# A change to a kernel

A Trainium2 kernel in raw Bass. Each change is traced through the code before it is run; then its result is given, and at the end why.

## The inputs

From the reference program:

~~~python
kernel_name = 'mk_conv_preact_d2_conv_nhwc384_r2_5b3025'
~~~

The reference program's inputs, by name, type and shape:

~~~text
x: float32 [16, 56, 56, 192]
L0_conv_A: float32 [192, 192]
L0_conv_Bm: float32 [192, 192]
L0_conv_Cm: float32 [192, 192]
L0_conv_ln1_w: float32 [192]
L0_conv_ln1_b: float32 [192]
L0_conv_ln2_w: float32 [192]
L0_conv_ln2_b: float32 [192]
L0_conv_W1: float32 [192, 768]
L0_conv_b1: float32 [768]
L0_conv_W2: float32 [768, 192]
L0_conv_b2: float32 [192]
L1_conv_qkv_w: float32 [576, 192]
L1_conv_qkv_b: float32 [576]
L1_conv_proj_w: float32 [192, 192]
L1_conv_proj_b: float32 [192]
L1_conv_rpb_table: float32 [169, 12]
~~~

## The kernel

This version passes the check below. Parts that the changes do not touch are left out, as marked.

~~~python
from contextlib import ExitStack
import numpy as np
import concourse.bass as bass
from concourse import mybir
fp32 = mybir.dt.float32
f32r = mybir.dt.float32r
ALU = mybir.AluOpType
ACT = mybir.ActivationFunctionType
AX = mybir.AxisListType
IMGS, SIDE, C = 16, 56, 192
WS = 7
CELLS = SIDE // WS
WINS = CELLS * CELLS
T = WS * WS
SHIFT = 3
GROUPS, CG = 32, C // 32
HID = 4 * C
# ... lines 18 to 25 stand in the diff
NTOK = TPC * P
FT = HID // P
STEPS = T * CHUNKS
GN_EPS = LN_EPS = 1e-5
UNITS = CELLS * IMGS
SLOT = 64
UP = CELLS // 2
# ... lines 33 to 35 left out
def upto(engine, semaphore, count):
    if isinstance(count, int) and count <= 0:
        return
    engine.wait_ge(semaphore, count)
def build(nc, x, A, Bm, Cm, ln1, ln2, W1, b1, W2, b2,
          qkvT, qkv_b, projT, proj_b, rpb, block_mean, identity, head_masks, onehot, shift_mask, out):
    top = ExitStack()
    def sem(name):
# ... lines 44 to 50 stand in the diff
        blockm = keep("blockm", [P, P])
        neg_half = keep("neg_half", [P, 256])
        acc_x = keep("acc_x", [P, NT, C])
        acc_x2 = keep("acc_x2", [P, NT, C])
        class Split:
            def __init__(self, ctx, name, cols):
                self.parts = [ctx.enter_context(nc.sbuf_tensor(f"{name}_{k}", [P, cols], f32r))
                              for k in ("a_hi", "a_lo", "b_hi", "b_lo")]
            def terms(self, data_hi, data_lo, cols, pick=lambda t: t):
                a_hi, a_lo, b_hi, b_lo = (w[:, cols] for w in self.parts)
                da, db, dl = pick(data_hi[:, 0, :]), pick(data_hi[:, 1, :]), pick(data_lo[:, :])
                return (a_hi, da), (a_hi, dl), (a_lo, da), (b_hi, db), (b_lo, db)
        with ExitStack() as ctx:
            def sb(name, shape, dt=fp32, where=ctx):
                return where.enter_context(nc.sbuf_tensor(name, shape, dt))
            def ps(name, shape, where=ctx):
                return where.enter_context(nc.psum_tensor(name, shape, fp32))
            R1 = sb("R1", [P, NT, C])
            M1 = sb("M1", [P, NT, C])
            W_B, W_A, W_C = (Split(ctx, name, C) for name in ("wB", "wA", "wC"))
# ... lines 71 to 77 left out
            with ExitStack() as pre:
# ... lines 79 to 100 left out
                def _(sp):
                    for k in range(NT):
                        if k >= 2:
                            sp.wait_ge(s_bn, k - 1)
                        sp.dma_start(xs[k % 2][:, :, :], x[k]).then_inc(s_xs[k % 2], 16)
                @block.scalar
                def _(act):
                    for dst, src in ((ident[:, :], identity), (blockm[:, :], block_mean),
# ... lines 109 to 111 left out
                        act.dma_start(dst, src).then_inc(s_w, 16)
                    for raw, src in ((raw_B, Bm), (raw_A, A), (raw_C, Cm), (raw_1, W1)):
                        act.dma_start(raw[:, :, :], src.rearrange("(k p) n -> p k n", p=P)).then_inc(s_w, 16)
# ... lines 115 to 134 left out
                def _(dve):
                    fold = [0]
                    def link(ins):
                        fold[0] += 1
                        ins.then_inc(s_fold, 1)
                        dve.wait_ge(s_fold, fold[0])
# ... lines 141 to 150 left out
                    dve.wait_ge(s_bn, NT)
# ... lines 152 to 166 left out
                    dve.scalar_tensor_tensor(out=gvar[:, :], in0=ps_h[:, 256:512], scalar=0.5,
                                             in1=gshift[:, :], op0=ALU.mult, op1=ALU.subtract).then_inc(s_tab, 1)
# ... lines 169 to 177 left out
                def _(pe):
                    pe.wait_ge(s_w, 16 * WEIGHT_LOADS)
                    rows = (P, CB)
# ... lines 181 to 194 left out
            xn = [sb(f"xn{b}", [P, TPC, C]) for b in range(2)]
# ... lines 196 to 223 left out
            s_t1, s_xh, s_xl = sem("xn_transposed"), sem("xn_hi_ready"), sem("xn_lo_ready")
# ... lines 225 to 246 left out
            def _(sp):
                def slot(t, c):
# ... lines 249 to 254 left out
                    if there(n - 1):
# ... lines 256 to 258 left out
                        sp.wait_ge(s_init, 1)
                        sp.wait_ge(s_x1, n)
                        for q in range(2):
# ... lines 262 to 277 left out
                            for src, dst in parts:
                                sp.dma_start(dst, src).then_inc(s_st[d], 16)
                slots(sp, slot)
                for d in range(2):
                    sp.wait_ge(s_st[d], STORES * T)
            @block.scalar
            def _(act):
# ... lines 285 to 288 left out
                def slot(t, c):
                    n = CHUNKS * t + c
                    if there(n + 1):
# ... lines 292 to 294 left out
                        for k, rows in enumerate((P, CB)):
                            last = act.activation(h_hi[d][0:rows, k, :], ps_h[0:rows, k, :], ACT.Identity,
                                                  bias=hbias[0:rows, k:k + 1])
                        last.then_inc(s_hh, 1)
                    if there(n):
                        for f in range(FT):
# ... lines 301 to 303 left out
                            act.activation(gT[:, f, :], ps_g[:, f % 2, :], ACT.Gelu,
                                           bias=b1f[:, f:f + 1]).then_inc(s_gelu, 1)
                    if there(n + 2):
                        act.wait_ge(s_t1, n + 3)
                        upto(act, s_scan, n + 1)
                        upper_parts(xn_hi[c], ps_h).then_inc(s_xh, 1)
# ... lines 310 to 314 left out
            def _(pool):
# ... lines 316 to 319 left out
                def slot(t, c):
# ... lines 321 to 324 left out
                    if there(n + 1):
# ... lines 326 to 328 left out
                        pool.tensor_tensor(res[d][:, :, :], xt[d][:, :, :],
                                           b2b[:, :].unsqueeze(1).to_broadcast([P, TPC, C]),
                                           ALU.add).then_inc(s_res, 1)
                        pool.wait_ge(s_ve2, n + 2)
                        pool.tensor_tensor(rsb[:, :], veb[:, :], neg_half[:, 0:TPC], ALU.pow).then_inc(s_rs2, 1)
                    if there(n - 1):
# ... lines 335 to 338 left out
                        pool.tensor_tensor(x1sq[:, :, :], x1[d][:, :, :], x1[d][:, :, :], ALU.mult).then_inc(s_sq, 1)
                        a = acc_x[:, TPC * d:TPC * (d + 1), :]
                        pool.tensor_tensor(a, a, x1[d][:, :, :], ALU.add).then_inc(s_acc1, 1)
                        pool.wait_ge(s_sq, n)
                        a = acc_x2[:, TPC * d:TPC * (d + 1), :]
                        pool.tensor_tensor(a, a, x1sq[:, :, :], ALU.add).then_inc(s_acc2, 1)
                slots(pool, slot)
            @block.vector
            def _(dve):
                def lower_parts(hi, lo, full, bias=None):
                    for k, rows, dst in ((0, P, lo[:, :]), (1, CB, hi[CB:P, 1, :])):
                        src, up = full[0:rows, k, :], hi[0:rows, k, :]
# ... lines 351 to 356 left out
                def slot(t, c):
# ... lines 358 to 361 left out
                    if there(n - 1):
# ... lines 363 to 367 left out
                        dve.tensor_tensor(two(x1[d]), tok(ps_o), two(res[d]), ALU.add).then_inc(s_x1, 1)
                    if there(n + 2):
# ... lines 370 to 372 left out
                        dve.tensor_tensor(xn[c][:, :, :], xt[c][:, :, :], R1[:, r, :], ALU.mult).then_inc(s_gs, 1)
                        dve.wait_ge(s_gs, n + 3)
                        dve.tensor_tensor(xn[c][:, :, :], xn[c][:, :, :], M1[:, r, :],
                                          ALU.subtract).then_inc(s_gn, 1)
# ... lines 377 to 386 left out
                        dve.tensor_scalar(vea[:, :], mva[:, :, 1], LN_EPS, None, ALU.add).then_inc(s_ve1, 1)
# ... lines 388 to 392 left out
                    if there(n + 1):
# ... lines 394 to 404 left out
                        dve.tensor_scalar(veb[:, :], mvb[:, :, 1], LN_EPS, None, ALU.add).then_inc(s_ve2, 1)
                        dve.wait_ge(s_res, n + 2)
                        dve.tensor_tensor(two(res[d]), tok(ps_r), two(res[d]), ALU.add).then_inc(s_rsum, 1)
# ... lines 408 to 413 left out
                    if there(n + 2):
                        dve.wait_ge(s_xh, n + 3)
                        lower_parts(xn_hi[c], xn_lo[c], ps_h).then_inc(s_xl, 1)
# ... lines 417 to 421 left out
            def _(pe):
# ... lines 423 to 429 left out
                def slot(t, c):
                    n = CHUNKS * t + c
                    if there(n + 1):
                        d = 1 - c
                        pe.wait_ge(s_xl, n + 2)
                        upto(pe, s_hl, n)
                        for m, rows in enumerate((P, CB)):
                            cols = slice(P * m, P * m + rows)
                            terms = (*W_B.terms(xn_hi[d], xn_lo[d], cols), *W_A.terms(h_hi[d], h_lo[d], cols))
# ... lines 439 to 441 left out
                    if there(n):
                        pe.wait_ge(s_yl, n + 1)
                        for f in range(FT):
                            if f >= 2:
                                pe.wait_ge(s_gelu, FT * n + f - 1)
                            terms = W_1.terms(y_hi, y_lo, slice(P * f, P * (f + 1)))
# ... lines 448 to 450 left out
                    if there(n + 1):
# ... lines 452 to 455 left out
                        for k in range(TPC):
                            terms = W_C.terms(h_hi[d], h_lo[d], slice(0, C), lambda v: v[:, P * k:P * (k + 1)])
# ... lines 458 to 460 left out
                    if there(n + 2):
                        pe.wait_ge(s_xn, n + 3)
                        upto(pe, s_hl, n + 2)
                        transposes(ps_h, xn[c]).then_inc(s_t1, 1)
# ... lines 465 to 472 left out
                    if there(n + 1):
                        pe.wait_ge(s_y, n + 2)
                        upto(pe, s_gelu, FT * n + FT)
                        transposes(ps_g, yb).then_inc(s_t2, 1)
# ... lines 477 to 482 stand in the diff
            def ps(name, shape):
                return ctx.enter_context(nc.psum_tensor(name, shape, fp32))
            NG = NT * GROUPS
            RPB = (2 * WS - 1) ** 2
            hot0, hot1 = sb("hot0", [P, T, P]), sb("hot1", [RPB - P, T, P])
            tab0, tab1 = sb("tab0", [P, HEADS]), sb("tab1", [RPB - P, HEADS])
            mask = sb("mask", [P, 4, T])
# ... lines 490 to 498 stand in the diff
            s_v2, s_p2, s_m2, s_s2 = sem("gn2_steps"), sem("gn2_rstd"), sem("gn2_sums"), sem("gn2_stored")
            s_b2 = sem("bias_gathered")
            block = ctx.enter_context(nc.Block())
            @block.sync
            def _(sp):
# ... lines 504 to 513 stand in the diff
                pool.tensor_tensor(rstd2[:, :], var2[:, :], neg_half[:, :], ALU.pow).then_inc(s_p2, 1)
            @block.tensor
            def _(pe):
                pe.wait_ge(s_v2, 1)
                pe.matmul(ps_m[:, :], blockm[:, :], pm2[:, :, :].rearrange("p a g -> p (a g)"),
                          start=True, stop=True).then_inc(s_m2, 1)
                pe.wait_ge(s_l, 16 * 5)
                for m in range(T):
                    dst = ps_b[:, m // MB, (m % MB) * HEADS:(m % MB + 1) * HEADS]
# ... lines 523 to 535 stand in the diff
                def link(ins):
                    done[0] += 1
                    ins.then_inc(s_v2, 1)
                    dve.wait_ge(s_v2, done[0])
                for k, acc in enumerate((acc_x, acc_x2)):
# ... lines 541 to 543 left out
                dve.wait_ge(s_m2, 1)
# ... lines 545 to 551 left out
                link(dve.tensor_tensor(shift2[:, :], mean2[:, :], rstd2[:, :], ALU.mult))
                link(dve.tensor_scalar(shift2[:, :], shift2[:, :], -1.0, None, ALU.mult))
                for tab, src in ((scale_ch, rstd2), (shift_ch, shift2)):
# ... lines 555 to 562 stand in the diff
                        for b in range(2):
                            m0, m1 = MB * b, min(MB * (b + 1), T)
                            src = ps_b[:, b, 0:(m1 - m0) * HEADS].rearrange("p (m h) -> p h m", h=HEADS)
                            msk = mask[:, 2 * r + k, m0:m1].unsqueeze(1).to_broadcast([P, HEADS, m1 - m0])
# ... lines 567 to 592 stand in the diff
            mx = [sb(f"mx{b}", [P, HEADS]) for b in range(UP)]
# ... lines 594 to 610 stand in the diff
            s_pt, s_ptc = sem("probs_transposed"), sem("probs_copied")
            s_pv, s_o = sem("values_summed"), sem("heads_ready")
            s_pj, s_yo = sem("projected"), sem("unit_out_ready")
            s_rs = sem("unit_residual")
            s_so = [sem(f"unit_stored{b}") for b in range(2)]
            LOADS = 2 + 1
# ... lines 617 to 623 stand in the diff
                    slot(i, 1, 0)
                with engine.Fori(last_row // 2, UNITS // 2 - 1) as i:
# ... lines 626 to 629 left out
            def is_unit(u):
                return not isinstance(u, int) or 0 <= u < UNITS
            def lagged(u, c, p):
# ... lines 633 to 659 stand in the diff
                        sp.wait_ge(s_yo, 2 * u)
                        for w in range(2):
# ... lines 662 to 668 stand in the diff
            @block.gpsimd
# ... lines 670 to 680 stand in the diff
                    e = E[p][:, :, 0:T]
                    pool.tensor_tensor(e, e, ri[p][:, :].unsqueeze(2).to_broadcast([P, HEADS, T]), ALU.mult)\
                        .then_inc(s_nm, 1)
                def slot(i, c, r):
                    u = 2 * i + c
                    for p in range(UP):
# ... lines 687 to 689 left out
                        if is_unit(u) and p == 0:
                            pool.wait_ge(s_xb[c], 16 * LOADS * (i + 1))
                            upto(pool, s_yo, 2 * (u - 1))
# ... lines 693 to 730 stand in the diff
                    for p in range(UP):
                        lu, lc, lp = lagged(u, c, p)
                        k = UP * u + p - 2
                        if is_unit(lu):
# ... lines 735 to 756 stand in the diff
                            act.wait_ge(s_sub, k + 1)
# ... lines 758 to 778 stand in the diff
                    if half == 0:
# ... lines 780 to 786 stand in the diff
                                src)
                    last.then_inc(s_vx, 1)
                def finish(i, c, half):
                    v, d = 2 * i + c - 1, 1 - c
                    dve.wait_ge(s_pj, 2 * v + half + 1)
                    if half == 0:
# ... lines 793 to 799 stand in the diff
                    nxt = is_unit(u + 1)
                    for p in range(UP):
                        pu, pp = (u, p - 1) if p else (u - 1, UP - 1)
                        if is_unit(pu):
                            k = UP * u + p - 1
                            dve.wait_ge(s_ex, k + 1)
                            dve.tensor_reduce(sm[pp][:, :], E[pp][:, :, 0:T], AX.X, ALU.add).then_inc(s_sm, 1)
                            dve.wait_ge(s_sm, k + 1)
# ... lines 808 to 813 stand in the diff
                            tab = bias_tab[r][p // (UP - 1)][:, :, :].rearrange("p (a h) m -> p a (h m)", a=2)
                            dve.scalar_tensor_tensor(out=L[p][:, :, :].rearrange("p (a h) m -> p a (h m)", a=2),
                                                     in0=ps_s[:, :, 0:HEADS // 2 * T], scalar=HD ** -0.5,
                                                     in1=tab, op0=ALU.mult, op1=ALU.add).then_inc(s_lg, 1)
# ... lines 818 to 820 left out
                            dve.tensor_tensor(L[p][:, :, :], L[p][:, :, :],
                                              mx[p][:, :].unsqueeze(2).to_broadcast([P, HEADS, T]),
                                              ALU.subtract).then_inc(s_sub, 1)
                        if nxt and p == 2:
                            spread(i, c, 0)
                        if is_unit(u - 1) and p in (0, 3):
                            finish(i, c, p // 3)
# ... lines 828 to 886 stand in the diff
                def slot(i, c, r):
                    u = 2 * i + c
                    v = u + 1
                    nxt = is_unit(v)
                    for p in range(UP):
                        lu, lc, lp = lagged(u, c, p)
                        if is_unit(lu):
                            k = UP * u + p - 2
# ... lines 895 to 901 stand in the diff
                        if nxt:
# ... lines 903 to 949 stand in the diff
def by_window(a):
    a = np.asarray(a).reshape(NT, 2, CELLS, WS, CELLS, WS, C)
    return np.ascontiguousarray(a.transpose(0, 1, 2, 4, 3, 5, 6).reshape(NT, P, T, C))
def by_column(*vectors, rows):
    return np.ascontiguousarray(np.stack([np.asarray(v).reshape(-1, rows).T for v in vectors], 2))
def from_units(a):
    tok = np.array(cell_tokens())
    row = (WS * (np.arange(CELLS)[:, None] + tok[:, 0]) + tok[:, 2]) % SIDE
    col = (WS * (np.arange(CELLS)[:, None] + tok[:, 1]) + tok[:, 3]) % SIDE
    a = np.asarray(a).reshape(CELLS, IMGS, CELLS, T, C)
    y = np.empty((IMGS, SIDE, SIDE, C), a.dtype)
    y[np.arange(IMGS)[None, :, None, None], row[:, None, None, :], col[None, None, :, :]] = a
    return y
def shape_constants():
# ... lines 964 to 971 stand in the diff
    rel = (yi[:, None] - yi[None, :] + WS - 1) * (2 * WS - 1) + xi[:, None] - xi[None, :] + WS - 1
    onehot = np.zeros(((2 * WS - 1) ** 2, T, P), f)
    for w in range(2):
        onehot[rel.T, np.arange(T)[:, None], SLOT * w + np.arange(T)[None, :]] = 1
# ... lines 976 to 987 left out
def kernel(**inputs):
# ... lines 989 to 992 left out
    arrays = {"x": by_window(inputs["x"])}
    twice = np.r_[0:C, P:C]
    for name in ("W2", "b2"):
        arrays[name] = plain("L0_conv_" + name)
    for name in ("A", "Bm", "Cm", "W1"):
        arrays[name] = np.ascontiguousarray(np.asarray(inputs["L0_conv_" + name])[twice])
# ... lines 999 to 1006 stand in the diff
    arrays.update(shape_constants())
    nc = bacc.Bacc("TRN2", target_bir_lowering=False, num_devices=1)
    args = {n: nc.dram_tensor("in_" + n, a.shape, fp32, kind="ExternalInput").ap() for n, a in arrays.items()}
    out = nc.dram_tensor("out", (UNITS, UP, 2, T, C), fp32, kind="ExternalOutput").ap()
# ... lines 1011 to 1013 left out
~~~

## The check

Each version is built for the chip and then run in the instruction-level simulator with its race detector on. The run must end, and the outputs must be finite and agree with the reference within bounds. A version can fail by a data race, a semaphore race, a deadlock, NaN or inf, wrong values, a read of memory that it has not written, or a refusal by the build. The simulator fills memory that was never written with NaN and refuses most reads of bytes that still belong to an earlier tile.

## Change 1, to the kernel above

~~~diff
--- before.py
+++ after.py
@@ -18,8 +18,7 @@
 HEADS, HD = 12, 16
 P = 128
 CB = C - P
-HALF = C // 2
-PAIRS = HALF // (2 * HD)
+JP = HEADS // 2
 NT = IMGS // 2
 TPC = 4
 CHUNKS = NT // TPC
@@ -44,7 +43,7 @@
         return top.enter_context(nc.semaphore(name))
     with top:
         x1_cells = nc.dram_tensor("x1_cells", [CROW, IMGS, CROW, T, C], fp32).ap()
-        gn2_cols = nc.dram_tensor("gn2_cols", [CELLS, IMGS, HALF, 4], fp32).ap()
+        gn2_rows = nc.dram_tensor("gn2_rows", [IMGS, 2, C], fp32).ap()
         def keep(name, shape):
             return top.enter_context(nc.sbuf_tensor(name, shape, fp32))
         ident = keep("ident", [P, P])
@@ -477,6 +476,7 @@
                 slots(pe, slot)
         bias_tab = [[top.enter_context(nc.sbuf_tensor(f"bias_{r}{k}", [P, HEADS, T], fp32)) for k in range(2)]
                     for r in range(2)]
+        gn_rows = top.enter_context(nc.sbuf_tensor("gn_rows", [P, IMGS, 2 * C], fp32))
         with ExitStack() as ctx:
             def sb(name, shape):
                 return ctx.enter_context(nc.sbuf_tensor(name, shape, fp32))
@@ -490,9 +490,7 @@
             pm2 = sb("pm2", [P, 2, NG])
             mean2, var2, rstd2, shift2 = (sb(f"{w}2", [P, NG]) for w in ("mean", "var", "rstd", "shift"))
             scale_ch, shift_ch = sb("scale_ch", [P, NT, C]), sb("shift_ch", [P, NT, C])
-            gcol = sb("gcol", [HALF, IMGS, 4])
             ps_m = ps("ps_m", [P, 512])
-            ps_c = ps("ps_c", [P, IMGS, 2, 2])
             ps_b = ps("ps_b", [P, 2, 512])
             MB = 512 // HEADS
             s_l = sem("tables_loaded")
@@ -504,10 +502,14 @@
                 for dst, src in ((hot0[:, :, :], onehot[0:P]), (hot1[:, :, :], onehot[P:RPB]),
                                  (tab0[:, :], rpb[0:P]), (tab1[:, :], rpb[P:RPB]), (mask[:, :, :], shift_mask)):
                     sp.dma_start(dst, src).then_inc(s_l, 16)
-                sp.wait_ge(s_v2, 9)
-                for r in range(CELLS):
-                    sp.dma_start(gn2_cols[r].rearrange("i p s -> p i s"), gcol[:, :, :]).then_inc(s_s2, 16)
-                sp.wait_ge(s_s2, 16 * CELLS)
+                sp.wait_ge(s_v2, 8)
+                for q in range(2):
+                    for a, tab in enumerate((scale_ch, shift_ch)):
+                        sp.dma_start(gn2_rows[q:IMGS:2, a, :].unsqueeze(0), tab[WINS * q:WINS * q + 1, :, :]).then_inc(s_s2, 16)
+                sp.wait_ge(s_s2, 16 * 4)
+                sp.dma_start(gn_rows[:, :, :].rearrange("p i c -> p (i c)"),
+                             gn2_rows.rearrange("i a c -> (i a c)").partition_broadcast(P)).then_inc(s_s2, 16)
+                sp.wait_ge(s_s2, 16 * 5)
             @block.gpsimd
             def _(pool):
                 pool.wait_ge(s_v2, 5)
@@ -523,13 +525,6 @@
                     pe.matmul(dst, hot0[:, m, :], tab0[:, :], start=True, stop=False)
                     last = pe.matmul(dst, hot1[:, m, :], tab1[:, :], start=False, stop=True)
                 last.then_inc(s_b2, 1)
-                pe.wait_ge(s_v2, 8)
-                for k in range(NT):
-                    for a, tab in enumerate((scale_ch, shift_ch)):
-                        for h in range(2):
-                            last = pe.matmul(ps_c[0:HALF, 2 * k:2 * k + 2, a, h], tab[:, k, HALF * h:HALF * (h + 1)],
-                                             ident[:, 0:WINS + 1:WINS], start=True, stop=True)
-                last.then_inc(s_m2, 1)
             @block.vector
             def _(dve):
                 done = [0]
@@ -555,8 +550,6 @@
                     last = dve.tensor_copy(tab[:, :, :].rearrange("p k (g e) -> p (k g) e", e=CG),
                                            src[:, :].unsqueeze(2).to_broadcast([P, NG, CG]))
                 link(last)
-                dve.wait_ge(s_m2, 2)
-                link(dve.tensor_copy(gcol[:, :, :], ps_c[0:HALF].rearrange("p i a h -> p i (a h)")))
                 dve.wait_ge(s_b2, 1)
                 for r in range(2):
                     for k in range(2):
@@ -567,26 +560,30 @@
                             last = dve.tensor_tensor(bias_tab[r][k][:, :, m0:m1], src, msk, ALU.add)
                 link(last)
         with ExitStack() as ctx:
-            def sb(name, shape):
-                return ctx.enter_context(nc.sbuf_tensor(name, shape, fp32))
+            def sb(name, shape, dt=fp32):
+                return ctx.enter_context(nc.sbuf_tensor(name, shape, dt))
             def ps(name, shape):
                 return ctx.enter_context(nc.psum_tensor(name, shape, fp32))
             UW = UP * P
             NW = 2 * UP
-            JP = 2 * PAIRS
-            wqkv = sb("wqkv", [HALF, 2, 3 * C])
-            wp = sb("wp", [HALF, 2, C])
-            bqkv = sb("bqkv", [HALF, 3, 2])
-            hm = sb("hm", [HALF, 5])
-            bqm, bkm = sb("bqm", [HALF, 2, PAIRS]), sb("bkm", [HALF, 2, 2])
+            TE = T + T % 2
+            PA = P // (2 * HD)
+            JB = JP // 2
+            W_QKV = Split(ctx, "wqkv", 3 * C)
+            raw = sb("raw_qkv", [P, 2, 3 * C])
+            wp = sb("wp", [P, 2, C])
+            bqkv = sb("bqkv", [P, 5])
+            hm = sb("hm", [P, 2])
+            bkm = sb("bkm", [P, 2, 2])
             pbb = sb("pbb", [P, C])
             xb = [sb(f"xb{b}", [P, UP, C]) for b in range(2)]
-            gnc = [sb(f"gnc{b}", [HALF, 2, 2]) for b in range(2)]
+            gnr = [sb(f"gnr{b}", [P, 2 * C]) for b in range(2)]
+            xn = sb("xn_u", [P, UP, C])
             rs = [sb(f"rs{b}", [P, UP, C]) for b in range(2)]
             yo = [sb(f"yo{b}", [P, UP, C]) for b in range(2)]
-            xT = sb("xT", [HALF, 2, UW])
-            Qm = [sb(f"Qm{b}", [HALF, 2, PAIRS, NW, SLOT]) for b in range(2)]
-            Kp = [sb(f"Kp{b}", [HALF, 2, 2, NW, T]) for b in range(2)]
+            x_hi, x_lo = sb("x_hi", [P, 2, UW], f32r), sb("x_lo", [P, UW], f32r)
+            Qm = [sb(f"Qm{b}", [P, JP, NW, SLOT]) for b in range(2)]
+            Kp = [sb(f"Kp{b}", [P, 2, 2, NW, T]) for b in range(2)]
             Vx = [sb(f"Vx{b}", [P, NW, JP, 2 * HD]) for b in range(2)]
             L = [sb(f"L{b}", [P, HEADS, T]) for b in range(UP)]
             E = [sb(f"E{b}", [P, HEADS, SLOT]) for b in range(UP)]
@@ -594,17 +591,21 @@
             sm = [sb(f"sm{b}", [P, HEADS]) for b in range(UP)]
             ri = [sb(f"ri{b}", [P, HEADS]) for b in range(UP)]
             PT = [sb(f"PT{b}", [P, JP, P]) for b in range(2)]
-            oT = [[sb(f"oT{b}{p}", [HALF, 2, 2, SLOT]) for p in range(UP)] for b in range(2)]
+            oT = [[sb(f"oT{b}{p}", [P, 2, 2, SLOT]) for p in range(UP)] for b in range(2)]
             ps_s = ps("ps_s", [P, 2, 512])
             ps_t = ps("ps_t", [P, 2, 512])
             ps_v = [ps(f"ps_v{b}", [P, 512]) for b in range(2)]
-            ps_w = [ps(f"ps_w{b}", [P, 512]) for b in range(2)]
+            TURN, OUT0, QK, VAL, OUT1 = 0, 2, 3, 6, 8
+            banks = [ps(f"ps_w{b}", [P, 512]) for b in range(2)]
+            def ps_w(task, c):
+                return banks[(task + c) % 2]
             s_w3, s_i3 = sem("attention_weights_loaded"), sem("attention_init")
             s_pad = sem("attention_pads_set")
             s_xb = [sem(f"unit_loaded{b}") for b in range(2)]
-            s_tx, s_xT = sem("unit_transposed"), sem("unit_normed")
-            s_q, s_qm = sem("q_summed"), sem("q_masked")
-            s_k, s_kp = sem("k_summed"), sem("k_masked")
+            s_ns, s_nx = sem("unit_scaled"), sem("unit_normed")
+            s_tx, s_xh, s_xl = sem("unit_transposed"), sem("unit_upper_parts"), sem("unit_lower_parts")
+            s_ws3 = sem("attention_weights_upper_parts")
+            s_qk, s_qkm = sem("queries_keys_summed"), sem("queries_keys_masked")
             s_v, s_vx = sem("v_summed"), sem("v_spread")
             s_sc, s_lg, s_mx, s_sub = sem("scores_summed"), sem("logits"), sem("row_maxima"), sem("maxima_off")
             s_ex, s_sm, s_ri, s_nm = sem("exponentials"), sem("row_sums"), sem("row_reciprocals"), sem("probabilities")
@@ -617,7 +618,7 @@
             block = ctx.enter_context(nc.Block())
             def units(engine, slot):
                 last_row = IMGS * (CELLS - 1)
-                for u in range(-1, 4):
+                for u in range(-2, 4):
                     slot(u // 2, u % 2, 0)
                 with engine.Fori(2, last_row // 2) as i:
                     slot(i, 0, 0)
@@ -633,27 +634,25 @@
                 return (u, c, p - 2) if p >= 2 else (u - 1, 1 - c, p + 2)
             @block.sync
             def _(sp):
-                for dst, src in ((wqkv[:, :, :], qkvT.rearrange("(h p) n -> p h n", h=2)),
-                                 (wp[:, :, :], projT.rearrange("(h p) n -> p h n", h=2)),
-                                 (bqkv[:, :, :], qkv_b),
+                for dst, src in ((raw[:, :, :], qkvT.rearrange("(k p) n -> p k n", p=P)),
+                                 (wp[:, 0, :], projT[0:P]), (wp[0:CB, 1, :], projT[P:C]),
+                                 (bqkv[:, :], qkv_b),
                                  (hm[:, :], head_masks), (pbb[:, :], proj_b.partition_broadcast(P))):
                     sp.dma_start(dst, src).then_inc(s_w3, 16)
                 sp.wait_ge(s_pad, 1)
                 x1_rows = x1_cells.rearrange("r k w t c -> (r k) w t c")
-                cols = gn2_cols.rearrange("r k p s -> (r k) p s")
                 def load(i, c):
                     u = 2 * i + c
                     for w in range(2):
                         src = x1_rows[bass.ds(u + IMGS, 1), w + 1:w + 2 * UP:2, :, :].rearrange("u w t c -> (u t) w c")
                         sp.dma_start(xb[c][SLOT * w:SLOT * w + T, :, :], src).then_inc(s_xb[c], 16)
-                    sp.dma_start(gnc[c][:, :, :].rearrange("p s h -> p (s h)"),
-                                 cols[bass.ds(u, 1), :, :].rearrange("u p s -> (u p) s"))\
+                    sp.dma_start(gnr[c][:, :], gn_rows[:, bass.ds(u % IMGS, 1), :].rearrange("p u c -> p (u c)"))\
                       .then_inc(s_xb[c], 16)
                 def slot(i, c, r):
                     u = 2 * i + c
                     if is_unit(u + 2):
                         upto(sp, s_rs, u + 1)
-                        upto(sp, s_xT, 2 * u + 2)
+                        upto(sp, s_nx, u + 1)
                         load(i + 1, c)
                     if is_unit(u - 1):
                         d = 1 - c
@@ -662,7 +661,6 @@
                             src = yo[d][SLOT * w:SLOT * w + T, :, :]
                             sp.dma_start(out[bass.ds(u - 1, 1), :, w, :, :].rearrange("u p t c -> (u t) p c"), src)\
                               .then_inc(s_so[d], 16)
-                load(0, 0)
                 units(sp, slot)
                 for d in range(2):
                     sp.wait_ge(s_so[d], 32 * UNITS // 2)
@@ -670,11 +668,17 @@
             def _(pool):
                 for b in range(2):
                     pool.memset(xb[b][:, :, :], 0.0)
-                    pool.memset(Qm[b][:, :, :, :, :], 0.0)
+                    pool.memset(Qm[b][:, :, :, :], 0.0)
+                    pool.memset(Kp[b][:, :, :, :, :], 0.0)
                     for p in range(UP):
                         pool.memset(oT[b][p][:, :, :, :], 0.0)
                 pool.memset(rs[0][:, :, :], 0.0).then_inc(s_pad, 1)
-                pool.wait_ge(s_w3, 16 * 5)
+                pool.wait_ge(s_w3, 16 * 6)
+                pool.wait_ge(s_ws3, 1)
+                for t in range(2):
+                    last = pool.tensor_tensor(W_QKV.parts[2 * t + 1][:, :], raw[:, t, :], W_QKV.parts[2 * t][:, :],
+                                              ALU.subtract)
+                last.then_inc(s_pad, 1)
                 def norm(u, p):
                     k = UP * u + p
                     pool.wait_ge(s_ri, k + 1)
@@ -693,38 +697,51 @@
                             pool.tensor_tensor(rs[c][:, :, :], xb[c][:, :, :],
                                                pbb[:, :].unsqueeze(1).to_broadcast([P, UP, C]), ALU.add)\
                                 .then_inc(s_rs, 1)
+                        if is_unit(u + 2) and p >= 2:
+                            if p == 2:
+                                pool.wait_ge(s_xb[c], 16 * LOADS * (i + 2))
+                                upto(pool, s_tx, 2 * (u + 2))
+                                pool.tensor_tensor(xn[:, :, :], xb[c][:, :, :],
+                                                   gnr[c][:, 0:C].unsqueeze(1).to_broadcast([P, UP, C]), ALU.mult)\
+                                    .then_inc(s_ns, 1)
+                            else:
+                                pool.wait_ge(s_ns, u + 3)
+                                pool.tensor_tensor(xn[:, :, :], xn[:, :, :],
+                                                   gnr[c][:, C:2 * C].unsqueeze(1).to_broadcast([P, UP, C]), ALU.add)\
+                                    .then_inc(s_nx, 1)
                 units(pool, slot)
             @block.scalar
             def _(act):
-                act.wait_ge(s_w3, 16 * 5)
+                act.wait_ge(s_w3, 16 * 6)
+                for t in range(2):
+                    last = act.activation(W_QKV.parts[2 * t][:, :], raw[:, t, :], ACT.Copy)
+                last.then_inc(s_ws3, 1)
                 act.wait_ge(s_i3, 2)
                 act.wait_ge(s_pad, 1)
-                def normed(i, c, h):
-                    v, d = 2 * i + c + 1, 1 - c
+                def upper(i, c, h):
+                    v, rows = 2 * i + c + 1, (P, CB)[h]
                     act.wait_ge(s_tx, 2 * v + h + 1)
                     if h == 0:
                         upto(act, s_v, 2 * v)
-                    act.activation(xT[:, h, :], ps_w[h][0:HALF, :], ACT.Identity,
-                                   scale=gnc[d][:, 0, h:h + 1], bias=gnc[d][:, 1, h:h + 1]).then_inc(s_xT, 1)
-                def query(i, c, h):
+                    act.activation(x_hi[0:rows, h, :], ps_w(TURN + h, c)[0:rows, :], ACT.Copy).then_inc(s_xh, 1)
+                def masked(i, c, m):
                     v, d = 2 * i + c + 1, 1 - c
-                    act.wait_ge(s_q, 2 * v + h + 1)
-                    if h == 0:
+                    full = ps_w(QK + m, c)[:, 0:NW * TE].rearrange("p (w t) -> p w t", t=TE)[:, :, 0:T]
+                    act.wait_ge(s_qk, 3 * v + m + 1)
+                    if m == 0:
                         upto(act, s_sc, UP * (v - 1))
-                    for j in range(PAIRS):
-                        last = act.activation(Qm[d][:, h, j, :, 0:T],
-                                              ps_w[1 - h][0:HALF, 0:NW * T].rearrange("p (w t) -> p w t", t=T),
-                                              ACT.Identity, scale=hm[:, j:j + 1], bias=bqm[:, h, j:j + 1])
-                    last.then_inc(s_qm, 1)
-                def key(i, c, h):
-                    v, d = 2 * i + c + 1, 1 - c
-                    act.wait_ge(s_k, 2 * v + h + 1)
-                    for e in range(2):
-                        last = act.activation(Kp[d][:, h, e, :, :],
-                                              ps_w[1 - h][0:HALF, 0:NW * T].rearrange("p (w t) -> p w t", t=T),
-                                              ACT.Identity, scale=hm[:, PAIRS + e:PAIRS + e + 1],
-                                              bias=bkm[:, h, e:e + 1])
-                    last.then_inc(s_kp, 1)
+                    queries = {0: range(PA), 1: range(PA, JP), 2: ()}[m]
+                    for j in queries:
+                        src = 2 * HD * j if m == 0 else CB + 2 * HD * (j - PA)
+                        dst = 2 * HD * (j % PA)
+                        last = act.activation(Qm[d][dst:dst + 2 * HD, j, :, 0:T], full[src:src + 2 * HD],
+                                              ACT.Identity, bias=bqkv[src:src + 2 * HD, m:m + 1])
+                    if m > 0:
+                        rows, k = (CB, 1) if m == 1 else (P, 0)
+                        for e in range(2):
+                            last = act.activation(Kp[d][0:rows, k, e, :, :], full[0:rows], ACT.Identity,
+                                                  scale=hm[0:rows, e:e + 1], bias=bkm[0:rows, e, k:k + 1])
+                    last.then_inc(s_qkm, 1)
                 def slot(i, c, r):
                     u = 2 * i + c
                     nxt = is_unit(u + 1)
@@ -735,22 +752,21 @@
                             act.wait_ge(s_pt, k + 1)
                             upto(act, s_pv, k - 1)
                             act.activation(PT[lp % 2][:, :, :].rearrange("p (a b) q -> p a (b q)", a=2),
-                                           ps_t[:, :, 0:PAIRS * P], ACT.Copy).then_inc(s_ptc, 1)
+                                           ps_t[:, :, 0:JB * P], ACT.Copy).then_inc(s_ptc, 1)
                         if nxt and p == 0:
-                            normed(i, c, 0)
-                            normed(i, c, 1)
+                            upper(i, c, 0)
+                            upper(i, c, 1)
                         if nxt and p == 1:
-                            query(i, c, 0)
-                            query(i, c, 1)
+                            masked(i, c, 0)
                         if nxt and p == 2:
-                            key(i, c, 1)
+                            masked(i, c, 2)
                         if is_unit(lu):
                             act.wait_ge(s_pv, k + 1)
                             upto(act, s_pj, 2 * (lu - 1))
-                            for h in range(2):
-                                src = ps_v[lp % 2][0:HALF, h * P:(h + 1) * P].rearrange("p (w t) -> p w t", w=2)
-                                last = act.activation(oT[lc][lp][:, h, :, 0:T], src[:, :, 0:T], ACT.Identity,
-                                                      bias=bqkv[:, 2, h:h + 1])
+                            for h, rows in enumerate((P, CB)):
+                                src = ps_v[lp % 2][0:rows, h * P:(h + 1) * P].rearrange("p (w t) -> p w t", w=2)
+                                last = act.activation(oT[lc][lp][0:rows, h, :, 0:T], src[:, :, 0:T], ACT.Identity,
+                                                      bias=bqkv[0:rows, 3 + h:4 + h])
                             last.then_inc(s_o, 1)
                         if is_unit(u):
                             k = UP * u + p
@@ -758,21 +774,27 @@
                             upto(act, s_pt, k - 3)
                             act.activation(E[p][:, :, 0:T], L[p][:, :, :], ACT.Exp).then_inc(s_ex, 1)
                         if nxt and p == 1:
-                            key(i, c, 0)
+                            masked(i, c, 1)
                 units(act, slot)
             @block.vector
             def _(dve):
+                dve.memset(wp[CB:P, 1, :], 0.0)
                 for b in range(2):
                     dve.memset(Vx[b][:, :, :, :], 0.0)
                 for p in range(UP):
                     last = dve.memset(E[p][:, :, :], 0.0)
                 last.then_inc(s_i3, 1)
-                dve.wait_ge(s_w3, 16 * 5)
-                for h in range(2):
-                    dve.tensor_scalar(bqm[:, h, :], hm[:, 0:PAIRS], bqkv[:, 0, h:h + 1], None, ALU.mult)
-                    last = dve.tensor_scalar(bkm[:, h, :], hm[:, PAIRS:PAIRS + 2], bqkv[:, 1, h:h + 1], None, ALU.mult)
+                dve.wait_ge(s_w3, 16 * 6)
+                for k, column in ((0, 2), (1, 1)):
+                    last = dve.tensor_scalar(bkm[:, :, k], hm[:, :], bqkv[:, column:column + 1], None, ALU.mult)
                 last.then_inc(s_i3, 1)
                 dve.wait_ge(s_i3, 2)
+                def lower(i, c, h):
+                    v, rows = 2 * i + c + 1, (P, CB)[h]
+                    dve.wait_ge(s_xh, 2 * v + h + 1)
+                    dst = x_lo[:, :] if h == 0 else x_hi[CB:P, 1, :]
+                    dve.tensor_tensor(dst, ps_w(TURN + h, c)[0:rows, :], x_hi[0:rows, h, :],
+                                      ALU.subtract).then_inc(s_xl, 1)
                 def spread(i, c, half):
                     v, d = 2 * i + c + 1, 1 - c
                     dve.wait_ge(s_v, 2 * v + half + 1)
@@ -780,7 +802,7 @@
                         upto(dve, s_pv, UP * (v - 1))
                     for w in range(2):
                         for e in range(2):
-                            src = ps_w[1 - half][SLOT * w:SLOT * (w + 1), 0:2 * C]\
+                            src = ps_w(VAL + half, c)[SLOT * w:SLOT * (w + 1), 0:2 * C]\
                                 .rearrange("p (a j e) -> p a j e", a=2, j=JP)[:, :, :, HD * e:HD * (e + 1)]
                             last = dve.tensor_copy(
                                 Vx[d][SLOT * e:SLOT * (e + 1), 4 * half + w:4 * half + w + 3:2, :, HD * e:HD * (e + 1)],
@@ -793,7 +815,7 @@
                         dve.wait_ge(s_rs, v + 1)
                         upto(dve, s_so[d], 32 * (i if c else i - 1))
                     ab = slice(2 * half, 2 * half + 2)
-                    dve.tensor_tensor(yo[d][:, ab, :], ps_w[half][:, 0:2 * C].rearrange("p (a c) -> p a c", a=2),
+                    dve.tensor_tensor(yo[d][:, ab, :], ps_w(OUT1 if half else OUT0, c)[:, 0:2 * C].rearrange("p (a c) -> p a c", a=2),
                                       rs[d][:, ab, :], ALU.add).then_inc(s_yo, 1)
                 def slot(i, c, r):
                     u = 2 * i + c
@@ -808,6 +830,9 @@
                             dve.reciprocal(ri[pp][:, :], sm[pp][:, :]).then_inc(s_ri, 1)
                         if nxt and p == 3:
                             spread(i, c, 1)
+                        if nxt and p == 0:
+                            lower(i, c, 0)
+                            lower(i, c, 1)
                         if is_unit(u):
                             k = UP * u + p
                             dve.wait_ge(s_sc, k + 1)
@@ -828,59 +853,58 @@
                 units(dve, slot)
             @block.tensor
             def _(pe):
-                pe.wait_ge(s_w3, 16 * 5)
+                pe.wait_ge(s_w3, 16 * 6)
                 pe.wait_ge(s_i3, 2)
-                pe.wait_ge(s_pad, 1)
+                pe.wait_ge(s_pad, 2)
                 def turn(i, c, h):
-                    v, d = 2 * i + c + 1, 1 - c
+                    v, rows = 2 * i + c + 1, (P, CB)[h]
                     if h == 0:
-                        pe.wait_ge(s_xb[d], 16 * LOADS * (i + 1 if c == 0 else i + 2))
+                        pe.wait_ge(s_nx, v + 1)
                         upto(pe, s_vx, 2 * v)
-                    else:
                         upto(pe, s_yo, 2 * (v - 2))
                     for p in range(UP):
-                        last = pe.transpose(ps_w[h][0:HALF, P * p:P * (p + 1)],
-                                            xb[d][:, p, HALF * h:HALF * (h + 1)], ident[:, :])
+                        last = pe.transpose(ps_w(TURN + h, c)[0:rows, P * p:P * (p + 1)],
+                                            xn[:, p, P * h:P * h + rows], ident[:, :])
                     last.then_inc(s_tx, 1)
-                def project(h, part, done):
-                    for k in range(2):
-                        last = pe.matmul(ps_w[1 - h][0:HALF, 0:NW * T].rearrange("p (w t) -> p w t", t=T),
-                                         wqkv[:, k, C * part + HALF * h:C * part + HALF * (h + 1)],
-                                         xT[:, k, :].rearrange("p (w t) -> p w t", t=SLOT)[:, :, 0:T],
-                                         start=(k == 0), stop=(k == 1))
-                    last.then_inc(done, 1)
-                def query(v, h):
-                    if h == 0:
-                        pe.wait_ge(s_xT, 2 * v + 2)
+                def project(i, c, m):
+                    v = 2 * i + c + 1
+                    if m == 0:
+                        pe.wait_ge(s_xl, 2 * v + 2)
+                    elif m == 1:
+                        upto(pe, s_yo, 2 * (v - 2) + 1)
                     else:
-                        upto(pe, s_yo, 2 * (v - 2) + 1)
-                    project(h, 0, s_q)
-                def key(v, h):
-                    pe.wait_ge(s_qm, 2 * v + h + 1)
-                    project(h, 1, s_k)
-                def values(v, half):
-                    pe.wait_ge(s_kp, 2 * v + half + 1)
+                        pe.wait_ge(s_qkm, 3 * v + 1)
+                    terms = W_QKV.terms(x_hi, x_lo, slice(P * m, P * (m + 1)),
+                                        lambda a: a.rearrange("p (w t) -> p w t", t=SLOT)[:, :, 0:TE])
+                    for k, (w, x) in enumerate(terms):
+                        last = pe.matmul(ps_w(QK + m, c)[:, 0:NW * TE].rearrange("p (w t) -> p w t", t=TE), w, x,
+                                         start=(k == 0), stop=(k == len(terms) - 1))
+                    last.then_inc(s_qk, 1)
+                def values(i, c, half):
+                    v = 2 * i + c + 1
+                    pe.wait_ge(s_qkm, 3 * v + half + 2)
                     for a in range(2):
                         p = 2 * half + a
-                        for k in range(2):
-                            last = pe.matmul(ps_w[1 - half][:, C * a:C * (a + 1)], xT[:, k, P * p:P * (p + 1)],
-                                             wqkv[:, k, 2 * C:3 * C], start=(k == 0), stop=(k == 1))
+                        terms = W_QKV.terms(x_hi, x_lo, slice(2 * C, 3 * C), lambda t: t[:, P * p:P * (p + 1)])
+                        for k, (w, x) in enumerate(terms):
+                            last = pe.matmul(ps_w(VAL + half, c)[:, C * a:C * (a + 1)], x, w,
+                                             start=(k == 0), stop=(k == len(terms) - 1))
                     last.then_inc(s_v, 1)
                 def mix(i, c, half):
                     v, d = 2 * i + c - 1, 1 - c
                     pe.wait_ge(s_o, UP * v + 2 * half + 2)
                     if is_unit(v + 2):
                         if half == 0:
-                            pe.wait_ge(s_xT, 2 * (v + 2) + 1)
+                            pe.wait_ge(s_xl, 2 * (v + 2) + 1)
                         else:
                             pe.wait_ge(s_vx, 2 * (v + 2) + 1)
                     else:
                         pe.wait_ge(s_vx, 2 * UNITS)
-                        pe.wait_ge(s_yo, 2 * (v - 1) + half + 1)
+                        pe.wait_ge(s_yo, 2 * v + half)
                     for a in range(2):
                         p = 2 * half + a
                         for k in range(2):
-                            last = pe.matmul(ps_w[half][:, C * a:C * (a + 1)],
+                            last = pe.matmul(ps_w(OUT1 if half else OUT0, c)[:, C * a:C * (a + 1)],
                                              oT[d][p][:, k, :, :].rearrange("p w t -> p (w t)"),
                                              wp[:, k, :], start=(k == 0), stop=(k == 1))
                     last.then_inc(s_pj, 1)
@@ -895,7 +919,7 @@
                             pe.wait_ge(s_nm, k + 1)
                             upto(pe, s_ptc, k)
                             for j in range(JP):
-                                last = pe.transpose(ps_t[:, j // PAIRS, P * (j % PAIRS):P * (j % PAIRS + 1)],
+                                last = pe.transpose(ps_t[:, j // JB, P * (j % JB):P * (j % JB + 1)],
                                                     E[lp][:, 2 * j:2 * j + 2, :].rearrange("p h m -> p (h m)"),
                                                     ident[:, :])
                             last.then_inc(s_pt, 1)
@@ -903,47 +927,42 @@
                             if p == 0:
                                 turn(i, c, 0)
                             if p == 1:
-                                query(v, 0)
+                                project(i, c, 0)
                             if p == 2:
-                                key(v, 1)
+                                project(i, c, 2)
                             if p == 3:
-                                values(v, 1)
+                                values(i, c, 1)
                         if is_unit(u):
                             k = UP * u + p
                             if p == 0:
-                                pe.wait_ge(s_qm, 2 * u + 2)
-                                pe.wait_ge(s_kp, 2 * u + 2)
+                                pe.wait_ge(s_qkm, 3 * u + 3)
                             upto(pe, s_lg, k)
                             for w in range(2):
-                                for h in range(2):
-                                    for j in range(PAIRS):
-                                        last = pe.matmul(ps_s[SLOT * w:SLOT * (w + 1), h, 2 * T * j:2 * T * (j + 1)],
-                                                         Qm[c][:, h, j, 2 * p + w, :],
-                                                         Kp[c][:, h, :, 2 * p + w, :], start=True, stop=True)
+                                for j in range(JP):
+                                    last = pe.matmul(ps_s[SLOT * w:SLOT * (w + 1), j // JB,
+                                                          2 * T * (j % JB):2 * T * (j % JB + 1)],
+                                                     Qm[c][:, j, 2 * p + w, :],
+                                                     Kp[c][:, j // PA, :, 2 * p + w, :], start=True, stop=True)
                             last.then_inc(s_sc, 1)
                         if nxt and p == 0:
                             turn(i, c, 1)
                         if nxt and p == 1:
-                            query(v, 1)
+                            project(i, c, 1)
                         if nxt and p == 2:
-                            values(v, 0)
+                            values(i, c, 0)
                         if is_unit(lu):
                             k = UP * u + p - 2
                             pe.wait_ge(s_ptc, k + 1)
                             pe.wait_ge(s_vx, 2 * lu + 2)
                             upto(pe, s_o, k - 1)
                             for w in range(2):
-                                for h in range(2):
-                                    for j in range(PAIRS):
-                                        last = pe.matmul(
-                                            ps_v[lp % 2][2 * HD * j:2 * HD * (j + 1),
-                                                         P * h + SLOT * w:P * h + SLOT * w + T],
-                                            Vx[lc][:, 2 * lp + w, PAIRS * h + j, :],
-                                            PT[lp % 2][:, PAIRS * h + j, SLOT * w:SLOT * w + T],
-                                            start=True, stop=True)
+                                for j in range(JP):
+                                    row, col = 2 * HD * (j % PA), P * (j // PA) + SLOT * w
+                                    last = pe.matmul(ps_v[lp % 2][row:row + 2 * HD, col:col + T],
+                                                     Vx[lc][:, 2 * lp + w, j, :],
+                                                     PT[lp % 2][:, j, SLOT * w:SLOT * w + T],
+                                                     start=True, stop=True)
                             last.then_inc(s_pv, 1)
-                        if nxt and p == 1:
-                            key(v, 0)
                         if is_unit(u - 1) and p in (0, 3):
                             mix(i, c, p // 3)
                 units(pe, slot)
@@ -964,8 +983,7 @@
     f = np.float32
     part = np.arange(P)
     block_mean = ((part[:, None] // WINS) == (part[None, :] // WINS)).astype(f) / WINS
-    ch = np.arange(HALF)
-    masks = np.stack([(ch // (2 * HD) == j) for j in range(PAIRS)] + [(ch // HD % 2 == e) for e in range(2)], 1)
+    masks = np.stack([part // HD % 2 == e for e in range(2)], 1)
     tok = np.array(cell_tokens())
     yi = WS * tok[:, 0] + tok[:, 2] - SHIFT
     xi = WS * tok[:, 1] + tok[:, 3] - SHIFT
@@ -999,8 +1017,9 @@
     for name in ("ln1", "ln2"):
         arrays[name] = by_column(*(np.asarray(inputs[f"L0_conv_{name}_{k}"])[twice] for k in "wb"), rows=P)
     arrays["b1"] = by_column(inputs["L0_conv_b1"], rows=P)[:, :, 0]
-    arrays["qkvT"] = np.ascontiguousarray(np.asarray(inputs["L1_conv_qkv_w"]).T)
-    arrays["qkv_b"] = by_column(inputs["L1_conv_qkv_b"], rows=HALF)[:, :, 0].reshape(HALF, 3, 2)
+    columns = np.r_[0:P, C + P:2 * C, P:C, C:C + P, 2 * C:3 * C]
+    arrays["qkvT"] = np.ascontiguousarray(np.asarray(inputs["L1_conv_qkv_w"]).T[twice][:, columns])
+    arrays["qkv_b"] = by_column(np.asarray(inputs["L1_conv_qkv_b"])[np.r_[columns, 2 * C + P:3 * C]], rows=P)[:, :, 0]
     arrays["projT"] = np.ascontiguousarray(np.asarray(inputs["L1_conv_proj_w"]).T)
     arrays["proj_b"] = plain("L1_conv_proj_b")
     arrays["rpb"] = plain("L1_conv_rpb_table")
~~~

### Trace

1. Hunks in order.
   - Constants: `JP = 6` replaces HALF and PAIRS.
   - DRAM `gn2_rows [16,2,192]` replaces `gn2_cols`; SBUF `gn_rows [P,16,384]` is new.
   - Phase 2: gcol, ps_c, the PE transposes and one DVE link go; sync writes four row DMAs, then one broadcast (`s_s2`).
   - Phase 3 buffers: W_QKV, raw, wp, bqkv, hm, bkm, gnr, xn, x_hi/x_lo, Qm, Kp, oT; two PSUM banks rotate through `ps_w(task, c)`.
   - `units` starts at -2. Sync has new loads and counts. Pool has new memsets, low weight parts and xn.
   - Act has upper/masked; DVE has lower and bkm; PE has turn/project/values/mix/scores/pv.
   - Host: masks, column order, bias columns.

2. Space. Retained: 14336 (keeps) + 9408 (bias_tab) + 24576 (gn_rows) = 48320 bytes. Phase 3 adds about 133 KB (Qm 24576, Kp 12544, Vx 12288, E 12288, W_QKV 9216 and the rest), so about 181 KB against roughly 208 KiB. PSUM is 2+2+2+2 = 8 banks, which fits exactly.

3. Phase 2 rows. Does `sp.wait_ge(s_v2, 8)` cover both tables? The removed PE block waited for the same 8 before reading scale_ch and shift_ch, and the 8th link follows both copies. `tab[WINS*q:WINS*q+1]` is partition 0 or 64, image 2k+q, and the destination `q:IMGS:2` matches. Four DMAs give 64, awaited in full before the broadcast read; 80 is awaited before the block ends. The removed `s_m2` wait had its second producer removed with it. Each gn_rows row holds scale then shift, as `gnr[:, 0:C]` and `[:, C:2*C]` read it.

4. Load. For u=-2, `slot(-1,0)` issues load(0,0), replacing the removed prologue call; u=-1 issues load(0,1). Unit u is row*16+image, so `u % IMGS` is the image. In the loop this is a modulo on an expression inside `bass.ds`. The Trainium skill does not say whether it lowers; nothing printed shows it failing. Overwriting xb[c] and gnr[c] for u+2 waits `s_rs >= u+1` and `s_nx >= u+1`, which cover both pool readers of unit u.

5. Pool xn. For u=-2: s_xb[0] ≥ 48 is met by load(0,0), s_ns becomes 1, wait u+3=1, s_nx=1. Middle u=10: s_tx ≥ 24 means units up to 11 are transposed, so xn is free for unit 12; the wait is on PE slot 10, p=0. Could that cycle? PE at p=0 needs s_nx ≥ 12, produced in pool slot 9, and the norm of an earlier tile, so no cycle. The last, u=125, makes unit 127; `is_unit(128)` is false at u=126. The in-place add waits s_ns.

6. Initial weights. s_w3 receives six DMAs: 96, as all waits now say. Act writes parts 0 and 2, incs s_ws3; pool then writes parts 1 and 3 and raises s_pad to 2, which PE awaits. `wp[64:128,1]` is zeroed by DVE before s_i3, while the DMA touches rows 0:64. Kp is zeroed before Act's s_pad wait, so its rows 64:128 at k=1 read as zero.

7. Host layout. The `columns` give q0:128 | k128:192, q128:192 | k0:128 | v. Bias has 576+64=640 values, five columns; columns 3 and 4 serve v. In `masked`, m=0, j=3 uses partitions 96:128 on both sides; m=1, j=4 reads 64:96 and writes 0:32 with bias rows 64:96. bkm uses column 2 for k=0 and column 1 for k=1, matching. Scores use `Kp[:, j // PA]` and block rows 32*(j%4), which agree. pv for j=3 writes PSUM partitions 96:128; the Trainium skill's "TensorE: Matmul & The Clock Gate" permits output column tiles at 0/32/64/96.

8. Split products. raw has duplicated rows, so the b parts hold channels 128:192 twice. x_hi chunk 1 holds the high part in rows 0:64 and the low part in 64:128. The five terms give the high and low products. TE=50 reads slot column 49, which the transposes fill from the finite padded xn rows. 8*50=400 floats fit a bank; results use only 0:49.

9. Bank rotation. Nine tasks are issued on PE as turn0, turn1, mix0, project0, 1, 2, values0, values1, mix1, that is 0..8. Nine is odd and c flips, so tasks strictly alternate across slots. Each must await the consumer two tasks back:
   - turn0: previous values1, `s_vx >= 2v`, held.
   - turn1: previous mix1. Its `s_yo >= 2(v-2)` now sits under h==0, earlier in PE order; unit v-3 finishes in the preceding slot, so it holds and does not block.
   - mix0: turn0 read by Act and DVE, s_xl ≥ 2(u+1)+1.
   - project0: s_xl ≥ 2v+2. project1: s_yo ≥ 2(v-2)+1. project2: s_qkm ≥ 3v+1.
   - values0: s_qkm ≥ 3v+2. values1: 3v+3. mix1: s_vx ≥ 2(u+1)+1.

10. Edges of the rotation. Slot 0 has no mix: project1 has count -1 and no wait, but its bank was last turn0's, covered by project0's s_xl wait. Slot 127: mix0 is on bank 1, last used by values1, s_vx=256; mix1 is also on bank 1, s_yo ≥ 2*126+1=253 is finish half 0. Slot 128 works the same on bank 0 with 254 and 255.

11. Is x_hi/x_lo overwritten early? Act waits s_v ≥ 2v before upper 0; PE values are the last readers. DVE lower follows s_xh, so it inherits the order. Act and DVE read one turn bank only after s_xh, so no collision of readers. Masked m=0 waits s_sc ≥ 4(v-1), freeing Qm[d] and Kp[d].

12. Order at p=0: Act upper 1 needs turn1, after PE scores, which need s_lg from DVE's earlier slot; DVE lower 1 precedes this tile's logits, but PE has already issued the scores. At p=1, masked 1 is last on Act and project 1 precedes pv on PE; project 1 needs finish 0, whose mix0 was issued at p=0. At p=3, values 1 needs masked 2, done at p=2. No cycle appears. The tail of `units` is left out; its printed guards handle u=126 to 128.

13. Every count matches its producer. The riskiest access is project 1 writing over mix 0's bank, closed by `upto(pe, s_yo, 2 * (v - 2) + 1)`. What remains open is the builder's handling of `u % IMGS` and the f32r operands on Pool. The forecast is a pass.

Verdict before the run: it passes the check (chance of passing: 82 in 100).

### Result

The version passed the check.

## Why change 1 passed

A near version failed with a data race:

~~~text
PsumBankConflict: PSUM bank conflict (core 0): PE WRITE(ps_w0) and the earlier DVE READ(ps_w0) both use PSUM bank 6, partitions 0-31, and nothing orders them: the earlier instruction is DVE instruction #7926 and engine PE is only synchronized with DVE instructions through #7925.
Prior Instruction I-4954 : DVE TensorTensor wait:S[unit_stored1]>=2016 out=[dt.float32@yo1_set:[[768, 128], [1, 384]]] in=[dt.float32@ps_w0_set:[[512, 128], [1, 384]], dt.float32@rs1_set:[[768, 128], [1, 384]]] op=AluOpType.add  update:S[unit_out_ready]++1
[cut]
~~~

From that version to this one:

~~~diff
--- before.py
+++ after.py
@@ -901,5 +901,5 @@
                     else:
                         pe.wait_ge(s_vx, 2 * UNITS)
-                        pe.wait_ge(s_yo, 2 * (v - 1) + half + 1)
+                        pe.wait_ge(s_yo, 2 * v + half)
                     for a in range(2):
                         p = 2 * half + a
~~~

The tightest place is the tail, where only the two mixes of a slot still use `banks`. With `OUT0, OUT1 = 2, 8`, both halves choose the same bank. In slot u = 128, c = 0 and v = 127, and both write `ps_w0`. Mix half 1 must therefore follow `finish` half 0 of the same unit, which raises `s_yo` to 2·127 + 1 = 255. The line `pe.wait_ge(s_yo, 2 * v + half)` asks for exactly 255.

The near version's `2 * (v - 1) + half + 1` gives 254, one short. Its message shows the DVE add into `yo1` reading `ps_w0` with `wait:S[unit_stored1]>=2016`. Since 32·63 = 2016, this is `finish` half 0 of unit 127, and PE is synchronized only through the DVE instruction before it. The PE side is likely mix half 1; its instruction is not printed.

In slot 127 the old count was also one short (252 against 253), but the PE wait on `s_lg` before the p = 3 scores covers the DVE read. Slot 128 has no scores. In the kernel before the change the old count was enough, because half 0 used `ps_w[0]` and half 1 used `ps_w[1]`. Slots 1 to 126 are kept apart by the nine alternating tasks and the wait two tasks back; slots -1 and 0 have no mix, and there `s_vx` and project 0's `s_xl` wait cover the reuse that does not alternate. The deciding rule, that PE may not write a bank while DVE reads it, is in the message and in the Trainium skill's page "PSUM — Partial Sum Buffer".

On a chip. No chip run of this version is shown, and a pass in the simulator leaves that open.

The trace in hindsight. The forecast was right. Steps 9 and 10 decided it: the first checks the bank rotation task by task, the second tests the tail with 253 and 255 for half 1, the counts the near version missed by one. Step 13 names project 1 over mix 0 as the riskiest access, while the near version broke in the tail that step 10 had closed. The pass settles the doubts of steps 4 and 13: the builder accepts `u % IMGS` inside `bass.ds` and the f32r operands on Pool. Step 12 leaned on the left-out tail of `units`, relying on the printed guards.

To carry over. When fixed PSUM banks per task become a rotation, recount each reuse wait in the final slots too, where skipped tasks can leave both halves of one unit as successive users of the same bank and remove waits that had ordered them by chance.
